# A change to a kernel

A Trainium2 kernel in raw Bass. Each change is traced through the code before it is run; then its result is given, and at the end why.

## The inputs

From the reference program:

~~~python
kernel_name = 'mk_gnn_preln_d1_gnn_r8_4d08a3'
_drawn_inputs = setup_inputs
def setup_inputs(seed: int=0):
    np.random.seed(seed)
    _w = jnp.asarray
    def _rec_inputs():
        import jax
        import jax.numpy as jnp
        _gk = jax.random.key(seed)
        x = -0.000202 + 1 * jax.random.normal(jax.random.fold_in(_gk, 1), (12500, 64), jnp.float32)
        src = jax.random.randint(jax.random.fold_in(_gk, 2), (400000,), 0, 12500, jnp.int32)
        dst = jax.random.randint(jax.random.fold_in(_gk, 3), (400000,), 0, 12500, jnp.int32)
        _o = jnp.argsort(dst, stable=True)
        src = src[_o]
        dst = dst[_o]
        edge_attr_32 = -5.16925e-05 + 1.00005 * jax.random.normal(jax.random.fold_in(_gk, 12), (400000, 32), jnp.float32)
        return (x, src, dst, edge_attr_32)
    x, src, dst, edge_attr_32 = _rec_inputs()
    def _L0_gnn_setup():
        import jax, jax.numpy as jnp
        import numpy as np
        N_NODES = 12500
        N_EDGES = 400000
        EDGE_OUT = 32
        HID = 128
        NODE_OUT = 64
        N_GRAPHS = 16
        key = jax.random.key(seed)
        ks = jax.random.split(key, 9)
        x = jax.random.normal(ks[0], (N_NODES, 64), dtype=jnp.float32)
        edge_index = jax.random.randint(ks[1], (2, N_EDGES), 0, N_NODES, dtype=jnp.int64)
        edge_attr = jax.random.normal(ks[2], (N_EDGES, EDGE_OUT), dtype=jnp.float32)
        u = jax.random.normal(ks[3], (N_GRAPHS, 1), dtype=jnp.float32)
        batch = jnp.sort(jax.random.randint(ks[4], (N_NODES,), 0, N_GRAPHS, dtype=jnp.int64))
        d_in = 3 * EDGE_OUT + 1
        W1 = jax.random.normal(ks[5], (d_in, HID), dtype=jnp.float32) / np.sqrt(d_in)
        b1 = jnp.zeros((HID,), dtype=jnp.float32)
        W2 = jax.random.normal(ks[6], (HID, NODE_OUT), dtype=jnp.float32) / np.sqrt(HID)
        b2 = jnp.zeros((NODE_OUT,), dtype=jnp.float32)
        return {'x': x, 'edge_index': edge_index, 'edge_attr': edge_attr, 'u': u, 'batch': batch, 'W1': W1, 'b1': b1, 'W2': W2, 'b2': b2}
    _L0_gnn_all = _L0_gnn_setup()
    _L0_gnn_in = {k: v for k, v in _L0_gnn_all.items() if k in ('u', 'W1', 'b1', 'W2', 'b2')}
    del _L0_gnn_all
    return {'x': x, 'src': src, 'dst': dst, 'edge_attr_32': edge_attr_32, 'L0_gnn_u': _L0_gnn_in['u'], 'L0_gnn_W1': _L0_gnn_in['W1'], 'L0_gnn_b1': _L0_gnn_in['b1'], 'L0_gnn_W2': _L0_gnn_in['W2'], 'L0_gnn_b2': _L0_gnn_in['b2']}
def setup_inputs(seed=0):
    import zlib
    import numpy as np
    out = dict(_drawn_inputs(seed))
    spreads = {'L0_gnn_b1': (0.0, 0.289), 'L0_gnn_b2': (0.0, 0.1)}
    factors = {'L0_gnn_u': 3.002}
    for name, (base, spread) in spreads.items():
        noise = np.random.default_rng([zlib.crc32(name.encode()), seed]).standard_normal(out[name].shape)
        drawn = base * np.exp(spread * noise) if base else spread * noise
        out[name] = jnp.asarray(drawn.astype(out[name].dtype))
    for name, factor in factors.items():
        out[name] = (out[name] * factor).astype(out[name].dtype)
    return out
~~~

## The kernel

This version passes the check below. Parts that the changes do not touch are left out, as marked.

~~~python
from contextlib import ExitStack
import numpy as np
import concourse.bass as bass
from concourse import mybir
FP32 = mybir.dt.float32
BF16 = mybir.dt.bfloat16
I32 = mybir.dt.int32
ALU = mybir.AluOpType
# ... lines 9 to 15 stand in the diff
FILLS = 6
FILL_CHUNKS = 17
PLANES = BASE[1] + FILLS * FILL_CHUNKS
assert BASE[-1] <= PLANES
def build(nc, x, src, edge_attr, u, w1, b1, w2, b2, out, rows):
    P = 128
    EDGES, FEAT = edge_attr.shape
# ... lines 23 to 25 left out
    TILES = EDGES // P
    GROUP = 5
    GROUPS = 5
    CHUNK = GROUP * GROUPS
    CHUNKS = TILES // CHUNK
    assert EDGES == P * CHUNK * CHUNKS
    G_ALL = CHUNKS * GROUPS
    SLOTS = 7
    COLS = SLOTS * FEAT
    ROUNDS = BLOCKS // (2 * SLOTS)
    HALVES = 2 * ROUNDS
    assert ROUNDS * 2 * SLOTS == BLOCKS
    CAT = 3 * FEAT
# ... lines 39 to 49 stand in the diff
    assert first[SEGS] == CHUNKS
    ranks = [s[1] for s in SEGMENTS]
# ... lines 52 to 60 stand in the diff
        out_levels = []
        while n > 1:
            out_levels.append((n // 2, n - n // 2))
            n -= n // 2
        return out_levels
    pair_base = [ROUNDS * sum(parts[:s]) for s in range(SEGS)]
    PAIRS = ROUNDS * sum(parts)
# ... lines 68 to 76 left out
    with ctx:
        def sb(name, shape, dt):
            return ctx.enter_context(nc.sbuf_tensor(name, shape, dt))
# ... lines 80 to 92 left out
        win = sb("win", [P, 2, DEPTH, COLS], FP32)
# ... lines 94 to 105 left out
        hot_block_t = lent[0:BLOCKS, 0, :, :]
        earlier = lent[:, 1, :, :]
        start_sb = sb("start_sb", [BLOCKS, GROUP, P], BF16)
        picked = sb("picked", [P, GROUP, P], BF16)
# ... lines 110 to 120 stand in the diff
        most = sb("most", [1, 1], FP32)
        turn = sb("turn", [1, 1], FP32)
        passes_i = sb("passes_i", [1, 1], I32)
        divisor = sb("divisor", [P, BLOCKS], FP32)
# ... lines 125 to 139 left out
            .rearrange("p (h r n) -> p h r n", h=2, r=HALF_LAST)
        start_ps = ps("start_ps", [P, BANK_COLS], FP32)
        hot_t_ps = ps("hot_t_ps", [P, 2 * BANK_COLS], BF16)
        same_ps = ps("same_ps", [P, 2 * BANK_COLS], FP32)
# ... lines 144 to 156 stand in the diff
        x_loaded = sem("x_loaded")
        const_made = sem("const_made")
        const_cast = sem("const_cast")
        split_done = sem("split_done")
# ... lines 161 to 163 left out
        early_filled = sem("early_filled")
        middle_filled = sem("middle_filled")
        late_filled = sem("late_filled")
# ... lines 167 to 175 left out
        left_step = sem("left_step")
        place_ready = sem("place_ready")
        picked_sum = sem("picked_sum")
        rank_clamped = sem("rank_clamped")
        position_ready = sem("position_ready")
        edges_loaded = [sem(f"edges_loaded{k}") for k in range(GROUPS)]
        edges_sent = [sem(f"edges_sent{k}") for k in range(GROUPS)]
        group_begun = sem("group_begun")
        win_loaded = [sem(f"win_loaded{h}") for h in range(2)]
        unit_step = sem("unit_step")
        win_raised = sem("win_raised")
        pairs_added = sem("pairs_added")
        unit_summed = sem("unit_summed")
        sum_folded = sem("sum_folded")
# ... lines 190 to 208 left out
        LAG_TRANSPOSE, LAG_SAME, LAG_EARLIER, LAG_PLACE = 1, 2, 3, 4
# ... lines 210 to 213 left out
        side_sums = [misc_ps[:, h * 256:h * 256 + COLS] for h in range(2)]
# ... lines 215 to 221 left out
        def place_slot(j):
            return place_ps[:, PLACE_BANK[j] * BANK_COLS:PLACE_BANK[j] * BANK_COLS + P]
        def has(n, lag):
            return n is None or lag <= n < G_ALL + lag
        def placed_segment(n, s):
# ... lines 227 to 232 stand in the diff
            return end
        def end_pass(eng, q, end):
            eng.wait_ge(passes_ready, q + 1)
            eng.sem_inc(pass_seen, 1)
            eng.reg_load(end, passes_i[0:1, 0:1])
            eng.wait_ge(pass_over, q + 1)
            eng.sem_inc(pass_seen, 1)
# ... lines 240 to 261 stand in the diff
            end = end_register(sp, "sp_end")
            sp.dma_start(src_i, src_view).then_inc(src_loaded, 16)
            def fill(plane, done):
                sp.dma_start(rows[bass.ds(plane * PLANE, PLANE), :].rearrange("(p k b) f -> p k (b f)", p=P, k=2),
                             zeros[:, :].unsqueeze(1).to_broadcast([P, 2, FILL])).then_inc(done, 16)
# ... lines 267 to 278 stand in the diff
            sp.dma_start(u_sb[:, :], u[0:1, :].to_broadcast([HID, 1])).then_inc(weights_loaded, 16)
            sp.dma_start(w2_sb[:, :], w2[:, :]).then_inc(weights_loaded, 16)
            sp.dma_start(b2_sb[:, :], b2.rearrange("(o n) -> o n", o=1).to_broadcast([P, NODE_OUT]))\
                .then_inc(weights_loaded, 16)
            sp.wait_ge(const_made, 1)
            with sp.Fori(0, end) as q:
                def load_x():
                    sp.wait_ge(x_cleared, 1)
                    for a, z in X_SPANS:
                        sp.dma_start(x_sb[a:z, :], x[a * BLOCKS:z * BLOCKS, :].rearrange("(p b) n -> p (b n)", b=BLOCKS))\
# ... lines 289 to 319 stand in the diff
                    p = q * PAIRS + (pair_base[LAST] + f // 2)
# ... lines 321 to 327 stand in the diff
                    for a, z in X_SPANS:
                        sp.dma_start(out[a * BLOCKS:z * BLOCKS, :].rearrange("(p b) n -> p b n", b=BLOCKS)
                                     [:, f * SLOTS:(f + 1) * SLOTS, :],
# ... lines 331 to 333 left out
                    if rest > 0:
                        at = FULL_P * BLOCKS + f * SLOTS
# ... lines 336 to 342 left out
                for k in range(LATE):
                    sp.wait_ge(out_written[k], q * OUT_SEMS[k] + OUT_SEMS[k])
                sp.sem_inc(pass_seen, 1)
                end_pass(sp, q, end)
        @block.gpsimd
        def _(pool):
# ... lines 349 to 358 left out
            for s in range(SEGS):
                nc.gpsimd.memset(shift[:, s, :], float(BASE[s])).then_inc(const_made, 1)
            nc.gpsimd.memset(run_sum[:, :, :], 0.0)
            nc.gpsimd.memset(run_max[:, :, :], -FLT_MAX).then_inc(results_cleared, 1)
            with pool.Fori(0, end) as q:
                for s in range(SEGS):
                    if s == 0:
                        pool.wait_ge(first_filled, q * (ranks[0] * 16) + ranks[0] * 16)
                    if s == 1:
                        pool.wait_ge(early_filled, q * (EARLY * 16) + EARLY * 16)
                    if s == 2:
                        pool.wait_ge(middle_filled, q * (MIDDLE * 16) + MIDDLE * 16)
                    if s == 3:
                        pool.wait_ge(late_filled, q * (REMAIN * 16) + REMAIN * 16)
                    pool.sem_inc(group_begun, 1)
                    with pool.Fori(first[s], first[s + 1]) as at:
# ... lines 375 to 381 stand in the diff
                                nc.gpsimd.indirect_dma_start(
                                    out=rows[:, :],
                                    out_offset=bass.IndirectOffsetOnAxis(ap=position[:, t:t + 1], axis=0),
                                    in_=edges[:, k, j * FEAT:(j + 1) * FEAT], in_offset=None)\
                                    .then_inc(edges_sent[k], 16)
                end_pass(pool, q, end)
        @block.tensor
        def _(pe):
            end = end_register(pe, "pe_end")
            pe.wait_ge(const_cast, 4)
            pe.wait_ge(const_made, 6 + SEGS)
            pe.sem_inc(unit_summed, 2)
            with pe.Fori(0, end) as q:
# ... lines 395 to 403 left out
                def match_tile(m, slot, j, begin):
# ... lines 405 to 409 left out
                    if j in (0, BANK_TILES):
                        a, z = ((0, BANK_TILES), (BANK_TILES, GROUP))[j // BANK_TILES]
                        nc.tensor.matmul(same_ps[:, a * P:z * P].rearrange("p (j m) -> p j m", m=P), ident_b[:, :],
                                         later_b[:, :].unsqueeze(1).to_broadcast([P, z - a, P]), start=True, stop=False,
                                         skip_group_check=True)
                    last = nc.tensor.matmul(same_ps[:, j * P:(j + 1) * P], hot, hot, start=False,
                                            stop=j in (BANK_TILES - 1, GROUP - 1), skip_group_check=True)
# ... lines 417 to 424 stand in the diff
                    if s > 0:
                        pe.wait_ge(count_copied, q * SEGS + s)
                    nc.tensor.matmul(start_ps[0:BLOCKS, 0:P], ident_f[0:BLOCKS, 0:BLOCKS], shift[:, s, :],
# ... lines 428 to 440 stand in the diff
                                     start=True, stop=False)
                    nc.tensor.matmul(place_slot(j), earlier[:, slot, j * P:(j + 1) * P], hot_owner[:, t, :],
                                     start=False, stop=True).then_inc(place_ready, 1)
                def step(c, at, n, g, s):
                    group = c * GROUPS + g
                    if has(n, LAG_PLACE) and opens(n):
                        open_segment(placed_segment(n, s))
                    fill = []
                    if has(n, LAG_TRANSPOSE):
                        fill += [(transpose_tile, LAG_TRANSPOSE, j) for j in range(GROUP)]
                    if has(n, LAG_SAME):
# ... lines 452 to 484 stand in the diff
                    h = f % 2
                    pe.wait_ge(pairs_added, q * HALVES + (f + 1))
                    pe.wait_ge(sum_folded, q * (PAIRS * 2) + (pair_base[LAST] * 2 + (2 if f < 2 else f + 1)))
# ... lines 488 to 495 left out
                    last.then_inc(unit_summed, 1)
# ... lines 497 to 530 left out
        def _(act):
# ... lines 532 to 535 left out
            with act.Fori(0, end) as q:
                def copy_count(value):
                    act.wait_ge(start_moved, value)
                    nc.scalar.activation(seg_count[:, :], start_ps[0:BLOCKS, 0:P], ACT.Copy).then_inc(count_copied, 1)
                def copy_start(m, j, s, opening, begin):
                    if opening and s > 0:
                        copy_count(m * GROUP + (q * SEGS + s))
                    act.wait_ge(start_moved, m * GROUP + (q * SEGS + (s + j + 1)))
                    if not begin:
                        act.wait_ge(place_ready, m * GROUP + (j + 1 - GROUP))
                    nc.scalar.activation(start_sb[:, j, :], start_ps[0:BLOCKS, 0:P], ACT.Copy)\
                        .then_inc(start_copied, 1)
                def mark_earlier(m, slot, part):
                    a, z = ((0, BANK_TILES), (BANK_TILES, GROUP))[part]
                    act.wait_ge(same_ready, m * 2 + (part + 1))
                    nc.scalar.activation(earlier[:, slot, a * P:z * P], same_ps[:, a * P:z * P], ACT.Relu)\
                        .then_inc(earlier_ready, 1)
                def step(c, at, n, g, s):
                    group = c * GROUPS + g
                    slot = (g - LAG_TRANSPOSE) % GROUPS
                    for j in range(GROUP):
                        if has(n, LAG_PLACE):
                            copy_start(group - LAG_PLACE, j, placed_segment(n, s), j == 0 and opens(n), n == LAG_PLACE)
                        if j in (0, 1) and has(n, LAG_EARLIER):
                            mark_earlier(group - LAG_EARLIER, (g - LAG_EARLIER) % GROUPS, j)
                        if j == 3 and has(n, LAG_TRANSPOSE):
                            act.wait_ge(hot_transposed, group - LAG_TRANSPOSE + 1)
                            nc.scalar.activation(hot_block_t[:, slot, 0:2 * P], hot_t_ps[0:BLOCKS, 0:2 * P], ACT.Copy)
# ... lines 564 to 576 stand in the diff
                    act.wait_ge(unit_summed, q * (PAIRS * 2) + (pair_base[LAST] * 2 + f + 3))
                    if f >= 2:
                        act.wait_ge(cat_transposed, q * (2 * HALVES) + (2 * f - 2))
# ... lines 580 to 582 left out
                    for b in range(SLOTS):
                        at = f * SLOTS + b
# ... lines 585 to 588 left out
                    for b in range(SLOTS):
                        at = f * SLOTS + b
# ... lines 591 to 613 left out
        def _(dve):
# ... lines 615 to 623 left out
            dve.sem_inc(win_raised, 2)
            dve.sem_inc(sum_folded, 2)
# ... lines 626 to 633 left out
            nc.vector.scalar_tensor_tensor(block_2[:, :, :], owner.unsqueeze(2).to_broadcast([P, TILES, 2]),
                                           -float(BLOCKS),
                                           src_f[:, :].unsqueeze(2).to_broadcast([P, TILES, 2]),
                                           ALU.mult, ALU.add).then_inc(split_done, 1)
# ... lines 638 to 640 left out
            with dve.Fori(0, end) as q:
# ... lines 642 to 648 left out
                def pick_rank(m, slot, j):
                    t = slot * GROUP + j
                    dve.wait_ge(place_ready, m * GROUP + (j + 1))
# ... lines 652 to 681 stand in the diff
                        if j in (2, 3) and has(n, 0):
                            a, z = g * GROUP, (g + 1) * GROUP
                            if j == 2:
                                make_hot(hot_block, block_2, BLOCKS, at, a, z)
                            else:
                                make_hot(hot_owner, owner_2, P, at, a, z).then_inc(hot_ready, 1)
# ... lines 688 to 700 stand in the diff
                    return nc.vector.scalar_tensor_tensor(
                        raised[:, h, a:z, :].rearrange("p r (b f) -> p r b f", f=FEAT),
                        mask.unsqueeze(3).to_broadcast([P, z - a, SLOTS, FEAT]), -FLT_MAX,
                        win[:, h, a:z, :].rearrange("p r (b f) -> p r b f", f=FEAT), ALU.mult, ALU.add)
                def raise_half(s, h, col, r, steps):
                    half = depth[s] // 2
                    raise_part(s, h, col, r, 0, half, steps).then_inc(unit_step, 1)
                    dve.wait_ge(unit_step, steps + 2)
                    raise_part(s, h, col, r, half, depth[s], steps + 2).then_inc(win_raised, 1)
                def take_ranks(s, steps, a, z):
                    for r in range(max(a, 1), z):
                        prior = raised[:, :, 0, :] if r == 1 else peak
                        if r > 1:
                            dve.wait_ge(unit_step, steps + (r + 5))
                        nc.vector.tensor_tensor(peak, raised[:, :, r, :], prior, ALU.max).then_inc(unit_step, 1)
                def keep_peak(s, col, steps):
                    dve.wait_ge(unit_step, steps + (depth[s] + 5))
                    mine = run_max[:, bass.ds(col, 2 * SLOTS), :]
                    nc.vector.tensor_tensor(mine, mine, peak_ps[:, 0:2 * COLS].rearrange("p (b f) -> p b f", f=FEAT),
                                            ALU.max).then_inc(unit_step, 1)
                def take_max(f, steps):
                    h, col = f % 2, f * SLOTS
                    left, done = depth[LAST], 1
                    for folded, kept in levels(depth[LAST]):
# ... lines 725 to 727 left out
                        dve.wait_ge(unit_step, steps + done)
                        left = kept
                    mine = run_max[:, col:col + SLOTS, :]
                    nc.vector.tensor_tensor(mine, mine, raised[:, h, 0, :].rearrange("p (b f) -> p b f", f=FEAT), ALU.max)\
                        .then_inc(half_peaked, 1)
                    dve.sem_inc(sum_folded, 1)
                def fold_sum(p, h, col, sums):
# ... lines 735 to 768 stand in the diff
                nc.vector.tensor_scalar(left_sum[:, :], left_sum[:, :], shift_all[:, 0:1], None, ALU.add)\
                    .then_inc(mlp_prep, 1)
                nc.vector.scalar_tensor_tensor(bias1[:, :], w1_u[:, :], u_sb[:, 0:1], b1_sb[:, :], ALU.mult, ALU.add)
                dve.wait_ge(mlp_prep, prep + 1)
                nc.vector.tensor_scalar(divisor[:, :], left_sum[:, :], 1.0, None, ALU.max).then_inc(mlp_prep, 1)
                nc.vector.tensor_scalar(nonempty[:, :], left_sum[:, :], 0.0, None, ALU.is_gt).then_inc(mlp_prep, 1)
# ... lines 775 to 777 left out
                nc.vector.reduce_max(most[:, :], most_ps, axis=AXIS_X).then_inc(turn_step, 1)
                dve.wait_ge(turn_step, q * 2 + 1)
                nc.vector.scalar_tensor_tensor(passes_i[:, :], most[:, :], 0.0, turn[:, :], ALU.is_gt, ALU.add)\
                    .then_inc(passes_ready, 1)
                nc.vector.tensor_scalar(turn[:, :], turn[:, :], 1.0, None, ALU.add).then_inc(turn_step, 1)
# ... lines 783 to 788 stand in the diff
                                        x_sb[:, :].rearrange("p (b n) -> p b n", n=NODE_OUT),
                                        b2_sb[:, :].unsqueeze(1).to_broadcast([P, BLOCKS, NODE_OUT]), ALU.add)\
                    .then_inc(x_biased, 1)
# ... lines 792 to 800 left out
                def raise_last(f):
                    h = f % 2
                    p = q * PAIRS + (pair_base[LAST] + f // 2)
                    dve.wait_ge(win_loaded[h], p * 16 + 16)
                    if f >= 2:
                        dve.wait_ge(unit_summed, p * 2 + (h + 1))
# ... lines 807 to 813 stand in the diff
                    dve.wait_ge(unit_step, q * STEPS + (step_base[LAST] + f * last_steps) + 1)
                    nc.vector.scalar_tensor_tensor(
                        raised[:, h, 0:depth[LAST], :].rearrange("p r (b f) -> p r b f", f=FEAT),
                        mask.unsqueeze(3).to_broadcast([P, depth[LAST], SLOTS, FEAT]), -FLT_MAX,
                        win[:, h, 0:depth[LAST], :].rearrange("p r (b f) -> p r b f", f=FEAT), ALU.mult, ALU.add)\
                        .then_inc(win_raised, 1)
                for f in range(HALVES + LAG_OUT):
# ... lines 821 to 824 left out
                    if f < HALVES:
                        dve.wait_ge(win_raised, q * (PAIRS * 2) + (pair_base[LAST] * 2 + f + 3))
# ... lines 827 to 833 left out
def kernel(x, src, dst, edge_attr_32, L0_gnn_u, L0_gnn_W1, L0_gnn_b1, L0_gnn_W2, L0_gnn_b2):
# ... lines 835 to 846 left out
    rows = nc.dram_tensor("sorted_rows", (PLANES * PLANE, feat), FP32, kind="Internal").ap()
# ... lines 848 to 850 left out
~~~

## The check

Each version is built for the chip and then run in the instruction-level simulator with its race detector on. The run must end, and the outputs must be finite and agree with the reference within bounds. A version can fail by a data race, a semaphore race, a deadlock, NaN or inf, wrong values, a read of memory that it has not written, or a refusal by the build. The simulator fills memory that was never written with NaN and refuses most reads of bytes that still belong to an earlier tile.

## Change 1, to the kernel above

~~~diff
--- before.py
+++ after.py
@@ -9,7 +9,8 @@
 ACT = mybir.ActivationFunctionType
 AXIS_X = mybir.AxisListType.X
 FLT_MAX = float(np.finfo(np.float32).max)
-SEGMENTS = [(4, 8, 1), (13, 14, 1), (57, 36, 3), (24, 18, 2), (17, 15, 1), (10, 12, 1)]
+SEGMENTS = [(4, 8, 1), (13, 14, 1), (66, 39, 3), (27, 22, 2), (11, 13, 1), (4, 8, 1)]
+FOLD_AT = [7, 20, 95]
 BLOCKS = 98
 PLANE = 128 * BLOCKS
 BASE = [1 + sum(s[1] + 1 for s in SEGMENTS[:k]) for k in range(len(SEGMENTS) + 1)]
@@ -39,11 +40,11 @@
     FULL_P = NODES // BLOCKS
     REST = NODES - FULL_P * BLOCKS
     BANK_COLS = 512
-    LEAD = 3
-    SP_LEAD = 1
+    RING = 16
     LAG_OUT = 2
     LAG_STORE = 5
-    EARLY, MIDDLE, REMAIN = 3 * FILLS, 8 * FILLS, 6 * FILLS
+    EARLY_END, MIDDLE_END, LATE_END = 4, 12, 18
+    EARLY, MIDDLE, REMAIN = [(z - a) * FILLS for a, z in ((1, EARLY_END), (EARLY_END, MIDDLE_END), (MIDDLE_END, LATE_END))]
     SEGS = len(SEGMENTS)
     LAST = SEGS - 1
     first = [sum(s[0] for s in SEGMENTS[:k]) for k in range(SEGS + 1)]
@@ -52,9 +53,13 @@
     parts = [s[2] for s in SEGMENTS]
     depth = [w // k for w, k in zip(ranks, parts)]
     assert all(d * k == w for d, k, w in zip(depth, parts, ranks)) and parts[LAST] == 1
-    for s in range(1, SEGS):
-        assert SEGMENTS[s][0] >= LEAD + ROUNDS * parts[s - 1]
-    assert first[1] == 4 and first[1] + 1 + ROUNDS * parts[0] <= 13 and first[2] == 17
+    FOLDED_EARLY = len(FOLD_AT)
+    for s in range(FOLDED_EARLY):
+        assert FOLD_AT[s] >= first[s + 1] + 2 and FOLD_AT[s] + ROUNDS * parts[s] <= CHUNKS
+        assert FOLD_AT[s] <= first[s + 1] + RING - 2
+        assert all((c - FOLD_AT[s]) % parts[s] == 0 for c in first if FOLD_AT[s] < c < FOLD_AT[s] + ROUNDS * parts[s])
+    assert LATE_END - 1 == FILL_CHUNKS and EARLY_END <= first[1] and MIDDLE_END <= first[2] and LATE_END <= first[3]
+    assert BASE[1] + EARLY >= BASE[2] and BASE[1] + EARLY + MIDDLE >= BASE[3]
     DEPTH = max(depth)
     RANKS = max(ranks)
     def levels(n):
@@ -110,11 +115,12 @@
         rank_f = sb("rank_f", [P, CHUNK], FP32)
         rank_c = sb("rank_c", [P, CHUNK], FP32)
         position = sb("position", [P, CHUNK], I32)
+        ahead = sb("ahead", [P, RING, CHUNK], I32)
         edges = sb("edges", [P, GROUPS, GROUP * FEAT], FP32)
         shift = sb("shift", [BLOCKS, SEGS, P], FP32)
         shift_all = sb("shift_all", [P, 1], FP32)
         seg_count = sb("seg_count", [BLOCKS, P], FP32)
-        left_t = sb("left_t", [P, BLOCKS], FP32)
+        left_t = sb("left_t", [P, SEGS, BLOCKS], FP32)
         left_sum = sb("left_sum", [P, BLOCKS], FP32)
         most_s = sb("most_s", [P, 1], FP32)
         most_p = sb("most_p", [P, 1], FP32)
@@ -144,13 +150,13 @@
         place_ps = ps("place_ps", [P, 2 * BANK_COLS], FP32)
         peak_ps = ps("peak_ps", [P, BANK_COLS], FP32)
         misc_ps = ps("misc_ps", [P, BANK_COLS], FP32)
-        count_ps = misc_ps[:, 0:BLOCKS]
+        count_ps = place_ps[:, BANK_COLS + P:BANK_COLS + P + BLOCKS]
         peak = peak_ps[:, 0:2 * COLS].rearrange("p (h n) -> p h n", h=2)
         beyond = peak_ps[:, 2 * COLS:BANK_COLS]
         assert -(-DEPTH // 2) * SLOTS <= BANK_COLS - 2 * COLS
         last_masks = [peak_ps[:, h * 128:h * 128 + depth[LAST] * SLOTS] for h in range(2)]
         assert depth[LAST] * SLOTS <= 128
-        most_ps = misc_ps[0:1, 128:128 + P]
+        most_ps = place_ps[0:1, 2 * P:3 * P]
         src_loaded = sem("src_loaded")
         weights_loaded = sem("weights_loaded")
         x_cleared = sem("x_cleared")
@@ -227,6 +233,10 @@
             return s if n is None else next(k for k in range(SEGS) if n - LAG_PLACE < first[k + 1] * GROUPS)
         def opens(n):
             return n is not None and n - LAG_PLACE in [c * GROUPS for c in first[0:SEGS]]
+        def lands(q, at):
+            return q * (16 + 32 * (CHUNKS - 1)) + (at * 32 + 16)
+        def sent(q, s):
+            return q * (CHUNKS * 16 * GROUP) + first[s + 1] * 16 * GROUP
         def end_register(eng, name):
             end = eng.alloc_register(name)
             eng.reg_mov(end, 1)
@@ -240,22 +250,51 @@
         def pair_at(s, q, r, j):
             return (s, q * PAIRS + (r * parts[s] + (pair_base[s] + j)), r * 2, j * depth[s],
                     q * STEPS + (r * (parts[s] * pair_steps[s]) + (step_base[s] + j * pair_steps[s])))
-        def run_chunks(eng, q, lead, chunk):
-            for s in range(SEGS):
-                a, z = first[s], first[s + 1]
-                ahead = lead if s > 0 else 1
-                for c in range(a, a + ahead):
-                    chunk(q * CHUNKS + c, c, c * GROUPS, s, None)
-                a += ahead
-                if s > 0:
-                    k = parts[s - 1]
-                    with eng.Fori(0, ROUNDS) as r:
-                        for j in range(k):
-                            chunk(q * CHUNKS + (r * k + (a + j)), r * k + (a + j), None, s, pair_at(s - 1, q, r, j))
-                    a += ROUNDS * k
-                if z > a:
+        def run_chunks(eng, q, chunk, begin_fold=None):
+            spans = [(FOLD_AT[k], FOLD_AT[k] + ROUNDS * parts[k]) for k in range(FOLDED_EARLY)]
+            cuts = sorted(c for c in {0, 1, 2, RING, RING + 1, CHUNKS} | set(first) | {c + 1 for c in first[0:SEGS]}
+                          | {c for span in spans for c in span} if not any(a < c < z for a, z in spans))
+            for a, z in zip(cuts, cuts[1:]):
+                s = next(k for k in range(SEGS) if a < first[k + 1])
+                if a in FOLD_AT:
+                    of = FOLD_AT.index(a)
+                    k = parts[of]
+                    assert z - a == ROUNDS * k
+                    if begin_fold is not None:
+                        begin_fold(of)
+                    opening = [(c - a) // k for c in first if a < c < z]
+                    edge = sorted({0, ROUNDS} | set(opening) | {r + 1 for r in opening})
+                    for ra, rz in zip(edge, edge[1:]):
+                        s = next(i for i in range(SEGS) if a + ra * k < first[i + 1])
+                        if ra in opening:
+                            for j in range(k):
+                                at = ra * k + (a + j)
+                                s = next(i for i in range(SEGS) if at < first[i + 1])
+                                chunk(q * CHUNKS + at, at, at * GROUPS if at in first else None, s,
+                                      pair_at(of, q, ra, j), a > RING)
+                        else:
+                            with eng.Fori(ra, rz) as r:
+                                for j in range(k):
+                                    chunk(q * CHUNKS + (r * k + (a + j)), r * k + (a + j), None, s,
+                                          pair_at(of, q, r, j), a > RING)
+                elif z == a + 1:
+                    chunk(q * CHUNKS + a, a, a * GROUPS if a in first or a < 2 else None, s, None, a > RING)
+                else:
                     with eng.Fori(a, z) as c:
-                        chunk(q * CHUNKS + c, c, None, s, None)
+                        chunk(q * CHUNKS + c, c, None, s, None, a > RING)
+        def load_half(eng, s, f, r, h):
+            plane = BASE[s] + r
+            part = rows[plane * PLANE:(plane + depth[s]) * PLANE, :]
+            eng.dma_start(win[:, h, 0:depth[s], :],
+                          part.rearrange("(w p b) f -> p w (b f)", p=P, b=BLOCKS)[:, :, bass.ds(f * COLS, COLS)])\
+                .then_inc(win_loaded[h], 16)
+        def run_folds(eng, q, fold, begin_fold=None):
+            for of in range(FOLDED_EARLY, LAST):
+                if begin_fold is not None:
+                    begin_fold(of)
+                with eng.Fori(0, ROUNDS) as r:
+                    for j in range(parts[of]):
+                        fold(pair_at(of, q, r, j))
         block = ctx.enter_context(nc.Block())
         @block.sync
         def _(sp):
@@ -267,12 +306,6 @@
             def load_group(c, at, k):
                 sp.dma_start(edges[:, k, :], edge_view[:, bass.ds((at * CHUNK + k * GROUP) * FEAT, GROUP * FEAT)])\
                     .then_inc(edges_loaded[k], 16)
-            def load_half(s, f, r, h):
-                plane = BASE[s] + r
-                part = rows[plane * PLANE:(plane + depth[s]) * PLANE, :]
-                sp.dma_start(win[:, h, 0:depth[s], :],
-                             part.rearrange("(w p b) f -> p w (b f)", p=P, b=BLOCKS)[:, :, bass.ds(f * COLS, COLS)])\
-                    .then_inc(win_loaded[h], 16)
             sp.dma_start(w1_sb[:, :], w1[0:CAT, :]).then_inc(weights_loaded, 16)
             sp.dma_start(w1_u[:, :], w1[CAT, :].rearrange("(h o) -> h o", o=1)).then_inc(weights_loaded, 16)
             sp.dma_start(b1_sb[:, :], b1.rearrange("(h o) -> h o", o=1)).then_inc(weights_loaded, 16)
@@ -289,31 +322,29 @@
                             .then_inc(x_loaded, 16)
                     sp.dma_start(x_sb[FULL_P:FULL_P + 1, 0:REST * NODE_OUT],
                                  x[FULL_P * BLOCKS:NODES, :].rearrange("(p b) n -> p (b n)", b=REST)).then_inc(x_loaded, 16)
-                def chunk(c, at, n, s, pair):
-                    done = early_filled if s == 0 else \
-                        middle_filled if s == 1 and (n is not None or pair is not None) else \
-                        late_filled if s == 1 or (s == 2 and (n is not None and n < (FILL_CHUNKS + 1) * GROUPS)) else None
-                    if n == 0:
-                        done = None
+                def chunk(at, done):
+                    c = q * CHUNKS + at
                     for k in range(GROUPS):
-                        if n != 0:
-                            sp.wait_ge(edges_sent[k], c * (16 * GROUP))
+                        sp.wait_ge(edges_sent[k], c * (16 * GROUP))
                         load_group(c, at, k)
                         if done is not None:
                             fill(at * FILLS + (BASE[1] - FILLS + k), done)
                             if k == GROUPS - 1:
                                 fill(at * FILLS + (BASE[1] - 1), done)
-                        if pair is not None and k in (2, 4):
-                            of, p, f, r, _ = pair
-                            h = k // 2 - 1
-                            sp.wait_ge(win_raised, p * 2 + (h + 1))
-                            sp.wait_ge(unit_summed, p * 2 + (h + 1))
-                            load_half(of, f + h, r, h)
-                    if n == first[3] * GROUPS:
-                        load_x()
+                        sp.wait_ge(position_ready, c * GROUPS + (k + 1))
+                        sp.dma_start(position[:, k * GROUP:(k + 1) * GROUP],
+                                     ahead[:, at % RING, k * GROUP:(k + 1) * GROUP]).then_inc(edges_loaded[k], 16)
                 for r in range(ranks[0]):
                     fill(BASE[0] + r, first_filled)
-                run_chunks(sp, q, SP_LEAD, chunk)
+                for k in range(GROUPS):
+                    load_group(q * CHUNKS, 0, k)
+                for a, z, done in ((1, EARLY_END, early_filled), (EARLY_END, MIDDLE_END, middle_filled),
+                                   (MIDDLE_END, LATE_END, late_filled), (LATE_END, first[3], None),
+                                   (first[3], CHUNKS, None)):
+                    if a == first[3]:
+                        load_x()
+                    with sp.Fori(a, z) as at:
+                        chunk(at, done)
                 for k in range(GROUPS):
                     sp.wait_ge(edges_sent[k], q * (CHUNKS * 16 * GROUP) + CHUNKS * 16 * GROUP)
                 def load_last(f):
@@ -321,7 +352,7 @@
                     sp.wait_ge(win_raised, p * 2 + (f % 2 + 1))
                     if f < 2:
                         sp.wait_ge(unit_summed, p * 2 + (f % 2 + 1))
-                    load_half(LAST, f, 0, f % 2)
+                    load_half(sp, LAST, f, 0, f % 2)
                 def store(f):
                     sp.wait_ge(out_added, q * HALVES + (f + 1))
                     k = f % LATE
@@ -375,7 +406,7 @@
                         c = q * CHUNKS + at
                         for k in range(GROUPS):
                             pool.wait_ge(position_ready, c * GROUPS + (k + 1))
-                            pool.wait_ge(edges_loaded[k], c * 16 + 16)
+                            pool.wait_ge(edges_loaded[k], lands(q, at))
                             pool.sem_inc(group_begun, 1)
                             for j in range(GROUP):
                                 t = k * GROUP + j
@@ -417,8 +448,7 @@
                     if j in (BANK_TILES - 1, GROUP - 1):
                         last.then_inc(same_ready, 1)
                 def turn_counts(s):
-                    if s > 0:
-                        pe.wait_ge(sum_folded, q * (PAIRS * 2) + (pair_base[s] * 2 + 2))
+                    pe.wait_ge(picked_sum, q * TILES + first[s + 1] * CHUNK)
                     nc.tensor.transpose(count_ps, seg_count[:, :], ident_f[0:BLOCKS, 0:BLOCKS])\
                         .then_inc(count_turned, 1)
                 def open_segment(s):
@@ -428,13 +458,15 @@
                                      start=True, stop=False, skip_group_check=True).then_inc(start_moved, 1)
                     if s > 0:
                         turn_counts(s - 1)
-                def place_tile(m, slot, j, begin):
+                def place_tile(m, slot, j, begin, opened):
                     t = slot * GROUP + j
                     if j == 0:
                         pe.wait_ge(earlier_ready, m * 2 + 2)
                     pe.wait_ge(start_copied, m * GROUP + (j + 1))
                     nc.tensor.matmul(start_ps[0:BLOCKS, 0:P], hot_block[:, t, :], hot_owner[:, t, :],
                                      start=False, stop=False, skip_group_check=True).then_inc(start_moved, 1)
+                    if j == 1 and opened > 0:
+                        pe.wait_ge(left_step, q * (3 * SEGS) + (3 * opened - 2))
                     if not begin or j >= PLACE_USER[j]:
                         pe.wait_ge(picked_sum, m * GROUP + (j + 1 - PLACE_USER[j]))
                     nc.tensor.matmul(place_slot(j), hot_block_t[:, slot, j * P:(j + 1) * P], start_sb[:, j, :],
@@ -452,33 +484,37 @@
                         fill += [(match_tile, LAG_SAME, j) for j in range(GROUP)]
                     for j in range(GROUP):
                         if has(n, LAG_PLACE):
-                            place_tile(group - LAG_PLACE, (g - LAG_PLACE) % GROUPS, j, n == LAG_PLACE)
+                            place_tile(group - LAG_PLACE, (g - LAG_PLACE) % GROUPS, j, n == LAG_PLACE,
+                                       placed_segment(n, s) if opens(n) else 0)
                         for work, lag, k in fill[2 * j:2 * j + 2]:
                             work(group - lag, (g - lag) % GROUPS, k, n == lag)
                 def sum_ranks(pair, h, a, z):
                     s, p, _, _, _ = pair
                     if a == 0:
                         pe.wait_ge(win_loaded[h], p * 16 + 16)
-                        pe.wait_ge(left_step, q * (3 * SEGS) + (3 * s + 3))
                         pe.wait_ge(sum_folded, p * 2 + (h + 2))
                     for r in range(a, z):
                         last = nc.tensor.matmul(side_sums[h], ident_f[:, :], win[:, h, r, :], start=(r == 0),
                                                 stop=(r == depth[s] - 1))
                     if z == depth[s]:
                         last.then_inc(unit_summed, 1)
-                def chunk(c, at, n, s, pair):
+                def chunk(c, at, n, s, pair, wrapped):
                     for g in range(GROUPS):
                         step(c, at, None if n is None else n + g, g, s)
-                        if pair is not None and g < 4:
+                        if pair is not None and g > 0:
                             half = depth[pair[0]] // 2
-                            sum_ranks(pair, g // 2, *((0, half), (half, depth[pair[0]]))[g % 2])
-                run_chunks(pe, q, LEAD, chunk)
+                            sum_ranks(pair, (g - 1) // 2, *((half, depth[pair[0]]), (0, half))[g % 2])
+                def fold(pair):
+                    for h in range(2):
+                        sum_ranks(pair, h, 0, depth[pair[0]])
+                run_chunks(pe, q, chunk)
                 for g in range(LAG_PLACE):
                     step(q * CHUNKS + CHUNKS, CHUNKS, G_ALL + g, g, LAST)
                 pe.wait_ge(count_copied, q * SEGS + SEGS)
                 turn_counts(LAST)
                 pe.wait_ge(left_step, q * (3 * SEGS) + 3 * SEGS)
                 nc.tensor.transpose(most_ps, most_p[:, :], ident_f[:, :]).then_inc(most_turned, 1)
+                run_folds(pe, q, fold)
                 pe.wait_ge(mlp_prep, q * 4 + 4)
                 pe.wait_ge(turn_step, q * 2 + 1)
                 def sum_last(f):
@@ -564,13 +600,27 @@
                     if has(n, LAG_TRANSPOSE):
                         nc.scalar.activation(hot_block_t[:, slot, 2 * P:], hot_t_ps[0:BLOCKS, 2 * P:GROUP * P], ACT.Copy)\
                             .then_inc(hot_copied, 1)
-                def chunk(c, at, n, s, pair):
+                def begin_fold(s):
+                    for k in range(GROUPS):
+                        act.wait_ge(edges_sent[k], sent(q, s))
+                def load_pair(pair, h):
+                    of, p, f, r, _ = pair
+                    act.wait_ge(win_raised, p * 2 + (h + 1))
+                    act.wait_ge(unit_summed, p * 2 + (h + 1))
+                    load_half(act, of, f + h, r, h)
+                def chunk(c, at, n, s, pair, wrapped):
                     for g in range(GROUPS):
+                        if pair is not None and g < 2:
+                            load_pair(pair, g)
                         step(c, at, None if n is None else n + g, g, s)
-                run_chunks(act, q, LEAD, chunk)
+                def fold(pair):
+                    for h in range(2):
+                        load_pair(pair, h)
+                run_chunks(act, q, chunk, begin_fold)
                 for g in range(LAG_PLACE):
                     step(q * CHUNKS + CHUNKS, CHUNKS, G_ALL + g, g, LAST)
                 copy_count(q * (TILES + SEGS) + TILES + SEGS)
+                run_folds(act, q, fold, begin_fold)
                 act.wait_ge(mlp_prep, q * 4 + 4)
                 def concatenate(f):
                     h = f % 2
@@ -652,30 +702,33 @@
                     nc.vector.tensor_tensor_reduce(out=picked[:, j, :], in0=place_slot(j), in1=hot_owner[:, t, :],
                                                    scale=1.0, scalar=0.0, op0=ALU.mult, op1=ALU.add,
                                                    accum_out=rank_f[:, t:t + 1]).then_inc(picked_sum, 1)
-                def make_positions(m, slot, c, at, s, begin):
+                def make_positions(m, slot, c, at, s, direct, wrapped):
                     mine = slice(slot * GROUP, (slot + 1) * GROUP)
                     dve.wait_ge(picked_sum, m * GROUP + GROUP)
                     nc.vector.tensor_scalar(rank_c[:, mine], rank_f[:, mine], float(BASE[s] + ranks[s]),
                                             float(BASE[s] - 1), ALU.min, ALU.max).then_inc(rank_clamped, 1)
                     dve.wait_ge(rank_clamped, m + 1)
-                    if not begin:
-                        dve.wait_ge(edges_sent[slot], c * (16 * GROUP))
-                    nc.vector.scalar_tensor_tensor(position[:, mine], rank_c[:, mine], float(PLANE),
+                    if wrapped:
+                        dve.wait_ge(edges_sent[slot], c * (16 * GROUP) - (RING - 1) * 16 * GROUP)
+                    place = position[:, mine] if direct else ahead[:, at % RING, mine]
+                    nc.vector.scalar_tensor_tensor(place, rank_c[:, mine], float(PLANE),
                                                    src_f[:, bass.ds(at * CHUNK + slot * GROUP, GROUP)],
                                                    ALU.mult, ALU.add).then_inc(position_ready, 1)
                 def take_counts(s):
                     done = q * (3 * SEGS) + 3 * s
                     dve.wait_ge(count_turned, q * SEGS + (s + 1))
-                    nc.vector.tensor_scalar(left_t[:, :], count_ps, -float(BASE[s]), None, ALU.add).then_inc(left_step, 1)
+                    nc.vector.tensor_scalar(left_t[:, s, :], count_ps, -float(BASE[s]), None, ALU.add).then_inc(left_step, 1)
                     dve.wait_ge(left_step, done + 1)
-                    nc.vector.tensor_tensor(left_sum[:, :], left_sum[:, :], left_t[:, :], ALU.add)
-                    nc.vector.reduce_max(most_s[:, :], left_t[:, :], axis=AXIS_X).then_inc(left_step, 1)
+                    nc.vector.tensor_tensor(left_sum[:, :], left_sum[:, :], left_t[:, s, :], ALU.add)
+                    nc.vector.reduce_max(most_s[:, :], left_t[:, s, :], axis=AXIS_X).then_inc(left_step, 1)
                     dve.wait_ge(left_step, done + 2)
                     nc.vector.scalar_tensor_tensor(most_p[:, :], most_s[:, :], -float(ranks[s]), most_p[:, :],
                                                    ALU.add, ALU.max).then_inc(left_step, 1)
-                def step(c, at, n, g, s):
+                def step(c, at, n, g, s, wrapped):
                     group = c * GROUPS + g
                     mine = placed_segment(n, s)
+                    if opens(n) and mine > 0:
+                        take_counts(mine - 1)
                     for j in range(GROUP):
                         if has(n, LAG_PLACE):
                             pick_rank(group - LAG_PLACE, (g - LAG_PLACE) % GROUPS, j)
@@ -688,13 +741,11 @@
                     if has(n, LAG_PLACE):
                         make_positions(group - LAG_PLACE, (g - LAG_PLACE) % GROUPS, c - 1 if g < LAG_PLACE else c,
                                        at - 1 if g < LAG_PLACE else at, mine,
-                                       n is not None and n < LAG_PLACE + GROUPS)
-                    if opens(n) and mine > 0:
-                        take_counts(mine - 1)
+                                       n is not None and n < LAG_PLACE + GROUPS, wrapped)
                 def raise_part(s, h, col, r, a, z, steps):
                     mask = beyond[:, 0:(z - a) * SLOTS].rearrange("p (r b) -> p r b", b=SLOTS)
                     nc.vector.tensor_tensor(mask,
-                                            left_t[:, bass.ds(col, SLOTS)].unsqueeze(1).to_broadcast([P, z - a, SLOTS]),
+                                            left_t[:, s, bass.ds(col, SLOTS)].unsqueeze(1).to_broadcast([P, z - a, SLOTS]),
                                             iota_f[:, r + a:r + z].unsqueeze(2).to_broadcast([P, z - a, SLOTS]),
                                             ALU.is_le).then_inc(unit_step, 1)
                     dve.wait_ge(unit_step, steps + 1)
@@ -735,34 +786,49 @@
                     dve.wait_ge(unit_summed, p * 2 + (h + 3))
                     mine = run_sum[:, bass.ds(col, SLOTS), :]
                     return nc.vector.tensor_tensor(mine, mine, sums.rearrange("p (b f) -> p b f", f=FEAT), ALU.add)
-                def chunk(c, at, n, s, pair):
+                def raise_pair(pair, h):
+                    of, p, f, r, steps = pair
+                    dve.wait_ge(win_loaded[h], p * 16 + 16)
+                    if h == 1:
+                        dve.wait_ge(win_raised, p * 2 + 3)
+                    raise_half(of, h, f * SLOTS + h * SLOTS, r, steps + 3 * h)
+                def max_ranks(pair, a, z):
+                    of, p, f, _, steps = pair
+                    if a == 0:
+                        dve.wait_ge(win_raised, p * 2 + 4)
+                    take_ranks(of, steps, a, z)
+                    if z == depth[of]:
+                        keep_peak(of, f * SLOTS, steps)
+                def add_sums(pair, h):
+                    _, p, f, _, _ = pair
+                    fold_sum(p, h, f * SLOTS + h * SLOTS, side_sums[h]).then_inc(sum_folded, 1)
+                def chunk(c, at, n, s, pair, wrapped):
                     for g in range(GROUPS):
-                        if pair is not None and g in (2, 4):
-                            _, p, f, _, _ = pair
-                            h = g // 2 - 1
-                            fold_sum(p, h, f * SLOTS + h * SLOTS, side_sums[h]).then_inc(sum_folded, 1)
-                        step(c, at, None if n is None else n + g, g, s)
+                        if pair is not None and g == 3:
+                            add_sums(pair, 0)
+                        step(c, at, None if n is None else n + g, g, s, wrapped)
                         if pair is None:
                             continue
-                        of, p, f, r, steps = pair
-                        col, half = f * SLOTS, depth[of] // 2
-                        if g in (0, 1):
-                            dve.wait_ge(win_loaded[g], p * 16 + 16)
-                            if g == 1:
-                                dve.wait_ge(win_raised, p * 2 + 3)
-                            raise_half(of, g, col + g * SLOTS, r, steps + 3 * g)
-                        if g == 2:
-                            dve.wait_ge(win_raised, p * 2 + 4)
-                            take_ranks(of, steps, 0, half)
+                        half = depth[pair[0]] // 2
+                        if g in (1, 2):
+                            raise_pair(pair, g - 1)
                         if g == 3:
-                            take_ranks(of, steps, half, depth[of])
-                            keep_peak(of, col, steps)
+                            max_ranks(pair, 0, half)
+                        if g == 4:
+                            max_ranks(pair, half, depth[pair[0]])
+                            add_sums(pair, 1)
+                def fold(pair):
+                    for h in range(2):
+                        raise_pair(pair, h)
+                    add_sums(pair, 0)
+                    max_ranks(pair, 0, depth[pair[0]])
+                    add_sums(pair, 1)
                 nc.vector.memset(left_sum[:, :], 0.0)
                 nc.vector.memset(most_p[:, :], -1.0)
                 dve.wait_ge(results_cleared, 1)
-                run_chunks(dve, q, LEAD, chunk)
+                run_chunks(dve, q, chunk)
                 for g in range(LAG_PLACE):
-                    step(q * CHUNKS + CHUNKS, CHUNKS, G_ALL + g, g, LAST)
+                    step(q * CHUNKS + CHUNKS, CHUNKS, G_ALL + g, g, LAST, True)
                 take_counts(LAST)
                 prep = q * 4
                 dve.wait_ge(weights_loaded, 6 * 16)
@@ -783,6 +849,7 @@
                 for s in range(SEGS):
                     nc.vector.tensor_scalar(shift[:, s, :], shift[:, s, :], -float(ranks[s]), None, ALU.add)
                 nc.vector.tensor_scalar(shift_all[:, :], shift_all[:, :], float(sum(ranks)), None, ALU.add)
+                run_folds(dve, q, fold)
                 dve.wait_ge(x_loaded, q * (16 * (len(X_SPANS) + 1)) + 16 * (len(X_SPANS) + 1))
                 dve.wait_ge(edges_sent[GROUPS - 1], q * (CHUNKS * 16 * GROUP) + CHUNKS * 16 * GROUP)
                 nc.vector.tensor_tensor(x_sb[:, :].rearrange("p (b n) -> p b n", n=NODE_OUT),
@@ -807,7 +874,7 @@
                     nc.vector.tensor_tensor(paired[:, h, :, :], win[:, h, 0:HALF_LAST, :],
                                             win[:, h, HALF_LAST:2 * HALF_LAST, :], ALU.add).then_inc(pairs_added, 1)
                     mask = last_masks[h].rearrange("p (r b) -> p r b", b=SLOTS)
-                    nc.vector.tensor_tensor(mask, left_t[:, f * SLOTS:(f + 1) * SLOTS].unsqueeze(1)
+                    nc.vector.tensor_tensor(mask, left_t[:, LAST, f * SLOTS:(f + 1) * SLOTS].unsqueeze(1)
                                             .to_broadcast([P, depth[LAST], SLOTS]),
                                             iota_f[:, 0:depth[LAST]].unsqueeze(2).to_broadcast([P, depth[LAST], SLOTS]),
                                             ALU.is_le).then_inc(unit_step, 1)
~~~

### Trace

1. Hunks in order.
 - SEGMENTS changes and FOLD_AT is new.
 - LEAD goes, RING=16 and the fill ends arrive, and the asserts are new.
 - `ahead` is new, and `left_t` gains a SEGS axis.
 - `count_ps` and `most_ps` move from misc_ps to place_ps.
 - `lands` and `sent` are new; `run_chunks` is rewritten; `load_half` is shared; `run_folds` is new.
 - SP gets a plain chunk loop that copies `ahead` into `position`.
 - Pool waits `lands`.
 - PE changes `turn_counts`, a wait at j == 1, and the fold schedule.
 - ACT takes the win loads.
 - DVE writes `ahead`, runs `take_counts` earlier, and reorders the folds.

2. Constants.
 - first = [0,4,17,83,110,121,125]; 3125 tiles give 125 chunks.
 - BASE = [1,10,25,65,88,102,111]; PLANES = 10+102 = 112, so `BASE[-1] <= PLANES` holds.
 - Depths are 8,14,13,11,13,8.
 - FOLD_AT asserts: 7>=6, 20>=19, 95>=85; ends 14, 27, 116; limits 18, 31, 97. The only inner opening is 110, and (110-95)%3 = 0.
 - Fills: 10+18=28>=25, and 28+48=76>=65.
 - The mask needs 7*7=49 of 64 columns.
 - All asserts hold. A node over a segment's capacity is met by the existing pass loop, through `most`.

3. Cuts, by hand: 0,1,2,4,5,7,14,16,17,18,20,27,83,84,95,116,121,122,125. Chunks 110 and 111 drop out inside the third fold and return as round 5, where at=110 gets n=550 and 111, 112 get None with s=4. Rounds 0..4 are 95..109 with s=3; round 6 is 113..115. Every segment opening has a concrete n, so `opens` fires at g=4. The schedule covers each chunk once.

4. Is `edges_loaded` ambiguous with two DMAs per chunk? Chunk 0 adds 16; each later chunk adds 32. `lands` gives 16 at 0, 48 at 1, 16+32*124=3984 at 124, and the next pass starts at that total. The wait needs the full sum, so neither DMA can stand in for the other. The next chunk's load follows `sp.wait_ge(edges_sent[k], c * (16 * GROUP))`, after all five scatters. This matches the Trainium skill's DMA page, where only the full count means landed.

5. Who writes `position`? For n=4..8 `direct` is true, so chunk 0 is DVE's own write. Chunk 1 is given n=5..9, since 1 is a cut and `a < 2`. From chunk 1 SP writes after edges_sent reaches c*80, so Pool's scatters have stopped reading it, and after position_ready c*5+k+1, so `ahead` is filled.

6. Can DVE overwrite an `ahead` slot too early? `wrapped` is a > 16. Chunk 16 is a single chunk with False: its g<4 steps write at=15, and g=4 writes at=16 in slot 0. Slot 0 was never used by chunk 0, which was direct. Chunk 17 waits (17-15)*80=160 for at=17, so chunk 1 has been scattered and its copy out of slot 1 is complete. For at=16 there the wait is 80. The closing steps pass True with c=124. No negative wait and no early reuse remain.

7. Fills: at=1 writes planes 10..15 and at=17 writes 106..111. Segment 1 scatters to 9..24 after planes 10..27. Segment 2 reaches 24..64 after the fill to 75. Segment 3 starts after the late fills. Concurrent fills are always above the scattering segment's planes.

8. Is a fold loaded before its rows are complete? ACT's `begin_fold` waits all five edges_sent at first[s+1]*80: 320 before chunk 7, 1360 before 20, 6640 before 95. The tail folds wait 8800 and 9680. SP waits for everything before LAST.

 Could this deadlock? ACT at 95 needs scatters through 82, whose positions were made by chunk 83. SP and Pool can finish these without ACT. The tail is likewise free.

9. Win reuse, pair p: ACT waits win_raised 2p+h+1 and unit_summed 2p+h+1. With initial 2 these mean half h of pair p-1 was raised and summed. PE sums h=0 at g=1,2 as (0,half),(half,depth), since g%2=1 selects the second tuple. h=1 is summed at g=3,4.

 For h=1 PE needs sum_folded 2p+3, which DVE gives at the start of g=3 after unit_summed 2p+3 from PE's g=2. The final add at g=4 waits 2p+4. ACT's h=1 load at chunk c waits on PE's c-1, g=4, which needs only earlier ACT work. No cycle appears, and misc_ps never has PE writing while DVE reads. SP's first LAST loads wait on the same counts, so the handover of win_loaded from ACT to SP is ordered.

10. DVE's unit_step counts: two halves add 3 each, so r=1 makes steps+7, r=2 waits steps+7, and keep_peak waits steps+depth+5. Moving the stages by one group keeps that order. In `fold`, raises, add, max, add keep the same totals.

11. PSUM: does count_ps in place_ps bank 1 collide with place slots? `turn_counts(s-1)` now waits picked_sum at first[s]*25 tiles, so DVE has finished all earlier picks. DVE then runs `take_counts` before this step's pick. PE writes slot 0 first, and at j == 1 waits left_step 3*opened-2, exactly the increment of DVE's count_ps read.

 PLACE_BANK stands in an omitted line; the guard at j == 1 fits slot 0 lying in bank 0. The Trainium skill's PSUM page makes the bank and quadrant the unit of collision, so this is the riskiest point. DVE needs only earlier picks and the transpose, so there is no cycle.

 most_ps in bank 0 is written after all picks and after left_step 3*SEGS; the end of the pass orders its read before the next pass.

12. `left_t[:, s, :]` is written at chunk first[s+1], g=4, and DVE itself waits left_step done+1 and done+2 before any fold, which starts two chunks later. The separate planes explain why folds can be late. left_sum uses the same plane.

13. Space and legality: `ahead` adds 1600 bytes and left_t 1960, while win loses 2*224*4=1792 as DEPTH falls from 15 to 14. The net change is small. ACT may issue plain DMAs; the new DVE outputs are int32 in SBUF. `at % RING` on a loop register shows no printed conflict.

14. Weighing: no certain fault is found. The riskiest new accesses are the count transpose beside place slots, closed by the picked_sum and `3 * opened - 2` waits, and ring reuse, closed by the edges_sent wait. The residual doubt is the unseen PLACE_BANK and the dynamic modulo. The forecast is a pass.

Verdict before the run: it passes the check (chance of passing: 79 in 100).

### Result

The version passed the check.

## Why change 1 passed

A near version deadlocked:

~~~text
DeadlockException: Deadlock detected!
simulate(): machine quiescent with 23 timeline(s) still parked — deadlock:
  Core 0: DVE waits for PE, PE waits for DVE.
  The program has branches, so an instruction said to be still to come may never run.
  Core 0: DVE is stuck at I-20954 (CustomDveAnt, kernel.py:701): place_ready (Sem123) is 175 and must be >= 176. PE I-1825 (Matmult, kernel.py:473) adds 1 on each pass of its loop, and PE is stuck in that loop at I-3570; 649 more instructions would add to it.
[cut]
~~~

From that version to this one:

~~~diff
--- before.py
+++ after.py
@@ -266,4 +266,5 @@
                     edge = sorted({0, ROUNDS} | set(opening) | {r + 1 for r in opening})
                     for ra, rz in zip(edge, edge[1:]):
+                        s = next(i for i in range(SEGS) if a + ra * k < first[i + 1])
                         if ra in opening:
                             for j in range(k):
@@ -799,10 +800,11 @@
                     if z == depth[of]:
                         keep_peak(of, f * SLOTS, steps)
-                def add_sums(pair):
+                def add_sums(pair, h):
                     _, p, f, _, _ = pair
-                    for h in range(2):
-                        fold_sum(p, h, f * SLOTS + h * SLOTS, side_sums[h]).then_inc(sum_folded, 1)
+                    fold_sum(p, h, f * SLOTS + h * SLOTS, side_sums[h]).then_inc(sum_folded, 1)
                 def chunk(c, at, n, s, pair, wrapped):
                     for g in range(GROUPS):
+                        if pair is not None and g == 3:
+                            add_sums(pair, 0)
                         step(c, at, None if n is None else n + g, g, s, wrapped)
                         if pair is None:
@@ -815,10 +817,11 @@
                         if g == 4:
                             max_ranks(pair, half, depth[pair[0]])
-                            add_sums(pair)
+                            add_sums(pair, 1)
                 def fold(pair):
                     for h in range(2):
                         raise_pair(pair, h)
+                    add_sums(pair, 0)
                     max_ranks(pair, 0, depth[pair[0]])
-                    add_sums(pair)
+                    add_sums(pair, 1)
                 nc.vector.memset(left_sum[:, :], 0.0)
                 nc.vector.memset(most_p[:, :], -1.0)
~~~

The easiest place to break is the shared order of PE and DVE inside a folding chunk. The code's rule is in `sum_ranks`: at `a == 0` PE waits `sum_folded, p * 2 + (h + 2)`. For h=1 that is 2p+3, which is DVE's add of the h=0 half of the same pair, given the two initial increments. PE starts h=1 at g=3, before its `step` of g=4.

The passing version runs `add_sums(pair, 0)` at g == 3, before DVE's own `step`. It needs only `unit_summed` 2p+3, which PE posts at g=2, so no circle closes.

The near version made both adds after `step` of g=4. That step's first pick needs a placement that PE issues only after its g=3 sums, and those wait for the add. The message fits: `place_ready` 176 is tile 0 of group 35, so 5c+g-4=35 gives chunk 7, g=4, and 7 is `FOLD_AT[0]`. That PE was parked on `sum_folded` 3 is likely; its wait is cut from the message. In `fold`, the same split keeps PE's h=1 sums from waiting on an add behind `max_ranks`.

The added `s = next(...)` line is inert here, since `s` already carried 3 and then 4.

The trace in hindsight. The forecast was right. Step 9 decided it: 2p+3 given "at the start of g=3 after unit_summed 2p+3 from PE's g=2" is the order the near version lacked. Step 14 named other places as riskiest.

Step 12 is false in "which starts two chunks later": the early folds start 7-4=3, 20-17=3 and 95-83=12 chunks after the next segment's first chunk; two is only the assert's minimum. Its ordering conclusion stands.

Step 11 rested on a guess about the left-out `PLACE_BANK`. The pass settles that doubt, and the modulo doubt, for the simulated run only; a chip is not run.

To carry over. When a fold is interleaved with pipeline steps on two engines, place each engine's waits and increments in group order and check that every add that the other engine awaits comes before the step that needs that engine's later work.
